# A change to a kernel

A Trainium2 kernel in raw Bass. Each change is traced through the code before it is run; then its result is given, and at the end why.

## The inputs

From the reference program:

~~~python
kernel_name = 'mk_sandwich_d1_jaxref_r4_0d2776'
~~~

The reference program's inputs, by name, type and shape:

~~~text
L0_attn_hidden_states: float32 [1, 2048, 1024]
L0_attn_Wq: float32 [1024, 1024]
L0_attn_Wk: float32 [1024, 1024]
L0_attn_Wv: float32 [1024, 1024]
L0_attn_Wo: float32 [1024, 1024]
L0_ffn_gate_codes: int32 [2752, 1024]
L0_ffn_gate_scales: float32 [2752, 16]
L0_ffn_up_codes: int32 [2752, 1024]
L0_ffn_up_scales: float32 [2752, 16]
L0_ffn_down_codes: int32 [1024, 2752]
L0_ffn_down_scales: float32 [1024, 43]
~~~

## The kernel

This version passes the check below. Parts that the changes do not touch are left out, as marked.

~~~python
from contextlib import ExitStack
import numpy as np
import concourse.bass as bass
from concourse import mybir
from concourse.alu_op_type import AluOpType as ALU
F32 = mybir.dt.float32
F16 = mybir.dt.float16
BF16 = mybir.dt.bfloat16
I32 = mybir.dt.int32
U32 = mybir.dt.uint32
ACT = mybir.ActivationFunctionType
AX_X = mybir.AxisListType.X
P = 128
S = 2048
E = 1024
HEADS = 16
# ... lines 17 to 20 left out
ST = S // P
KT = E // P
CH = 512
SC = S // CH
DV = D + 1
VW = 2 * DV
GW = 2 * P
NG = -(-I // GW)
HALF_TILE = I % P
IP = NG * GW
UNITS = KT * GW // CH
# ... lines 32 to 34 left out
QKV_DOWN = 2.0 ** -20
# ... lines 36 to 57 left out
class Signal:
    def __init__(self, sem, credit=0):
        self.sem, self.credit = sem, credit
    def done(self, item):
        return item + 1 + self.credit
    def room(self, item):
        return item + 1
class Loads:
    def __init__(self, sems, n=1):
        self.sems, self.n = sems, n
    def done(self, use):
        return (use + 1) * (16 * self.n)
class Step:
    def __init__(self, u, turn=None):
        self.u, self.turn = u, turn
    def has(self, k, n):
        return self.turn is not None or 0 <= self.u + k < n
    def item(self, k):
        return self.u + k if self.turn is None else self.turn * 2 + (self.u + k)
    def use(self, k):
        return (self.u + k) // 2 if self.turn is None else self.turn + (self.u + k) // 2
    def slot(self, k):
        return (self.u + k) % 2
def pipeline(eng, step, before, after, n):
    lo = after + after % 2
    hi = n - before - before % 2
    for s in range(-before, lo):
        step(Step(s))
    with eng.Fori(0, (hi - lo) // 2) as turn:
        for u in range(2):
            step(Step(lo + u, turn))
    for s in range(hi, n + after):
        step(Step(s))
class Count:
    def __init__(self, sem, base=0):
        self.sem, self.at = sem, base
# ... lines 94 to 96 left out
def build(nc, x, wq, wk, wv, wo, cos, sin, codes, scales, scales_flat, out):
    ctx = ExitStack()
    with ctx:
        def sb(name, shape, dt, c=ctx):
            return c.enter_context(nc.sbuf_tensor(name, shape, dt))
# ... lines 102 to 105 left out
        def signal(name, credit=0):
            return Signal(sem(name), credit)
        def loads(name, slots=1, n=1):
            return Loads([sem(f"{name}{i}") for i in range(slots)], n)
        qk_dram = nc.dram_tensor("qk_pairs", (2, HEADS, 2, D, S), F16, kind="Internal").ap()
        m_dram = nc.dram_tensor("row_max", (2, ST, P), F16, kind="Internal").ap()
        gu_dram = nc.dram_tensor("first_gate_up", (2, 2, UNITS, P, CH), F16, kind="Internal").ap()
# ... lines 113 to 124 left out
        wfac = sb("wfac", [P, 8], F32)
# ... lines 126 to 134 left out
        Q_, K_, O_, V_, G_, U_, D_ = range(7)
        def col(t, n):
            return t[:, n:n + 1]
        def powers(v, chain, a, b):
# ... lines 139 to 143 left out
            v.reciprocal(wfac[:, a:b], p2[:, a:b]).then_inc(chain.sem, chain.one())
            v.wait_ge(chain.sem, chain.at)
            v.tensor_scalar(wfac[:, a:b], wfac[:, a:b], W_SCALE, None, ALU.mult).then_inc(chain.sem, chain.one())
            v.wait_ge(chain.sem, chain.at)
        def product(v, chain, n, cols, factor):
            v.tensor_scalar(col(coef, n), col(p2, cols[0]), factor, None, ALU.mult).then_inc(chain.sem, chain.one())
            for c in cols[1:]:
                v.wait_ge(chain.sem, chain.at)
                v.tensor_scalar(col(coef, n), col(coef, n), col(p2, c), None, ALU.mult).then_inc(chain.sem, chain.one())
        CHUNK = 2 * P
        GROUP = 4 * CHUNK
        NQ = S // CHUNK
        groups3 = []
        for m in reversed(range(NQ)):
            pieces = [(kt, m * CHUNK, CHUNK) for kt in range(2 * m + 1)] + [(2 * m + 1, m * CHUNK + P, P)]
            for n in range(0, len(pieces), GROUP // CHUNK):
                groups3.append((m, n == 0, n + GROUP // CHUNK >= len(pieces), pieces[n:n + GROUP // CHUNK]))
        NGH = len(groups3)
        PAIR = 2 * NGH
        items = [(qt, c) for qt in reversed(range(ST)) for c in range(-(-(qt + 1) // SC))]
        NI = len(items)
        NX = NI + 1
        assert NX * 2 % 2 == 0 and NQ % 2 == 0
        per_slot = [[] for _ in range(NGH)]
        for k in range(NI):
            per_slot[k * NGH // NI].append(k)
        XLEAD, LAG_PV, P_RING, PT_RING = NGH + 8, 3, 2, 4
        assert PAIR % PT_RING == 0 and PAIR % P_RING == 0
        widths = [sum(w for _, _, w in pieces) for _, _, _, pieces in groups3]
        by_pool = [w > GROUP // 2 for w in widths]
        rank = [sum(by_pool[i] == by_pool[g] for i in range(g)) for g in range(NGH)]
        n_lo = {kind: sum(k == kind for k in by_pool) for kind in (True, False)}
        RING = 3
        FIRST_SLOTS = [4] + [3] * 12
        SECOND_SLOTS = [3, 2, 2] * 5 + [3, 2]
        assert sum(FIRST_SLOTS) == sum(SECOND_SLOTS) == NI
        maxima_in, turn_in = {}, {}
        y = XLEAD + 2
        for head in range(1, HEADS):
            counts = {1: FIRST_SLOTS, 2: SECOND_SLOTS}.get(head, [len(p) for p in per_slot])
            k = 0
            for n in counts:
                maxima_in[y] = [(head, i) for i in range(k, k + n)]
                k, y = k + n, y + 1
            turn_in[y] = head
        assert y == HEADS * NGH
# ... lines 190 to 200 stand in the diff
        s_guard = signal("s_guard")
        s_T = signal("s_T")
        s_m = signal("s_m", 1)
        s_shift = signal("s_shift")
        s_unset = signal("s_unset")
        s_X = signal("s_X")
# ... lines 207 to 212 left out
        def load_ring(sp, head):
            r = head % RING
            sp.dma_start(xq[r][:, :], both(0, head)).then_inc(d_X.sems[r], 16)
            for copy in range(2):
                sp.dma_start(xk[r][copy * D:(copy + 1) * D, :], part_of(1, head, 0)).then_inc(d_X.sems[r], 16)
        def load_low(sp, head):
            u = head % 2
            sp.dma_start(q2[u][0:D, :], part_of(0, head, 0)).then_inc(d_M.sems[u], 16)
            sp.dma_start(k2[u][0:D, :], part_of(1, head, 1)).then_inc(d_M.sems[u], 16)
        def spread_max(sp, head):
            t, u = divmod(head, 2)
            sp.wait_ge(s_m.sem, s_m.done(head))
            sp.dma_start(m_dram[u], m16[:, u, :]).then_inc(d_ms.sems[u], 16)
            sp.wait_ge(d_ms.sems[u], d_ms.done(t + 1))
            sp.dma_start(q2[u][D:P, :], m_dram[u:u + 1].rearrange("a t p -> a (t p)").to_broadcast([D, S])
                         ).then_inc(d_M.sems[u], 16)
        def piece(pe, banks, head, k):
            qt, c = items[k]
            w = min(CH, (qt + 1) * P - c * CH)
            b, r = (head % 2 * NX + k) % 2, head % RING
            diagonal = (qt + 1) * P - c * CH <= CH
            mm = pe.matmul(banks[:, b, 0:w], xq[r][:, qt * P:(qt + 1) * P], xk[r][:, c * CH:c * CH + w],
                           start=True, stop=not diagonal)
            if diagonal:
                mm = pe.matmul(banks[:, b, w - P:w], ident_bf[:, :], mask_bf[:, :], start=False, stop=True)
            mm.then_inc(s_X.sem, 1)
        def maximum(v, banks, head, k):
# ... lines 240 to 242 left out
            v.tensor_reduce(mx[:, qt, c:c + 1], banks[:, (head % 2 * NX + k) % 2, 0:w], AX_X, ALU.max,
                            negate=True).then_inc(s_xr.sem, 1)
        def turn_max(pe, banks, head):
            pe.wait_ge(s_nm.sem, s_nm.done(head))
            pe.transpose(banks[0:ST, (head % 2 * NX + NI) % 2, 0:P], nm[:, head % 2, :], ident[:, :]
                         ).then_inc(s_T.sem, 1)
        def shifted(v, banks, head):
# ... lines 250 to 252 left out
            v.tensor_scalar(m16[:, u, :], banks[0:ST, (u * NX + NI) % 2, 0:P], 1.0 / (D * GUARD),
                            shift[0:ST, 1:2], ALU.mult, ALU.add).then_inc(s_m.sem, 1)
        def row_maxima(v, head):
            v.wait_ge(s_xr.sem, s_xr.done(head * NI + NI - 1))
            v.tensor_reduce(nm[:, head % 2, :], mx[:, :, :], AX_X, ALU.min).then_inc(s_nm.sem, 1)
# ... lines 258 to 279 left out
        with nc.Block() as block:
# ... lines 281 to 302 left out
            def _(v):
# ... lines 304 to 316 left out
                v.tensor_reduce(col(absmax, V_), vmax[:, :], AX_X, ALU.max).then_inc(s_max0.sem, 1)
# ... lines 318 to 322 left out
                v.tensor_scalar(col(coef, 3), col(wfac, G_), 2.0 ** -45, None,
                                ALU.mult).then_inc(s_fac0.sem, 1)
# ... lines 325 to 329 left out
            def _(a):
                a.wait_ge(s_fac0.sem, s_fac0.done(0))
                for k in range(KT):
                    a.activation(wv_pair[:, 0, k, :], wv_f32[:, k, :], ACT.Copy,
                                 scale=col(wfac, V_)).then_inc(s_wvhi.sem, 1)
        c0.close()
        def layernorm_stats(v, chain, parts, st, variance):
            for n, part in enumerate(parts):
                v.bn_stats(st[:, 6 * n:6 * n + 6], part).then_inc(chain.sem, chain.one())
# ... lines 339 to 358 left out
        d_gu = loads("d_gu", 1, 4)
        def dequant_buffers(rows):
            cst, sst = rows[:, 0:2, :].bitcast(I32), rows[:, 2:4, :]
            line, below, above, code7 = rows[:, 4:8, :], rows[:, 8:10, :], rows[:, 10, :], rows[:, 11, :]
            return cst, sst, line, below, above, code7
        def load_unit(sp, buffers, n, slot, m, g, q, doubled=False):
            cst, sst = buffers[0:2]
            sp.wait_ge(s_c7.sem, s_c7.room(n))
            sp.wait_ge(s_w.sem, s_w.room(n))
# ... lines 368 to 398 left out
        def dequantise(v, buffers, n, slot, step):
# ... lines 400 to 420 left out
            else:
                v.wait_ge(s_nf.sem, s_nf.done(n))
                v.tensor_tensor(b, b, sst[:, slot, :], ALU.mult).then_inc(s_w.sem, 1)
# ... lines 424 to 454 left out
        with nc.Block() as block:
# ... lines 456 to 459 left out
            def _(sp):
# ... lines 461 to 463 left out
                def weights(i):
                    sp.wait_ge(s_wm.sem, s_wm.room(i))
                    for m in range(3):
                        sp.dma_start(wst[:, i % 2, m, :], w_parts[m][i]).then_inc(d_ws.sems[i % 2], 16)
# ... lines 468 to 493 left out
            def _(pe):
                pe.sem_inc(s_T1.sem, s_T1.credit)
                def transposes(i, u):
                    pe.wait_ge(s_h.sem, s_h.done(i))
                    pe.wait_ge(s_tlo.sem, s_tlo.room(i))
                    for k in range(KT):
                        mm = pe.transpose(tp[:, u, k, :], ht[:, u, k * P:(k + 1) * P], ident[:, :])
                    mm.then_inc(s_T1.sem, 1)
                def project(i, u):
                    pe.wait_ge(s_tlo.sem, s_tlo.done(i))
                    pe.wait_ge(s_vlo.sem, s_vlo.room(i))
                    for n in range(2):
                        for k in range(KT):
                            for a, b in ((0, 0), (0, 1), (1, 0)):
                                mm = pe.matmul(vp[:, u, n, :], hT[:, a, k, bass.ds(i * P, P)],
# ... lines 509 to 520 left out
            def _(a):
# ... lines 522 to 524 left out
                def v_hi(i, u):
                    a.wait_ge(s_V.sem, s_V.done(i))
                    a.activation(v_rows[:, bass.ds(i, 1), :, 0:D].rearrange("p a h d -> p (a h) d"),
                                 vp[:, u, :, :].rearrange("p n (h d) -> p (n h) d", d=D), ACT.Copy,
                                 scale=QKV_DOWN).then_inc(s_vhi.sem, 1)
                def first_high(n):
# ... lines 531 to 534 left out
                    a.activation(keep[:, n % 2, 0, :], ahead[3][:, n % 2, :], ACT.Copy,
                                 scale=col(wfac, G_ + m)).then_inc(s_whi.sem, 1)
# ... lines 537 to 540 left out
                for i in range(ST):
# ... lines 542 to 553 left out
                    if i == ST - 1:
# ... lines 555 to 557 left out
                        a.activation(wt_pair[:, 0, 0, :, :], wt[:, 0, :, :], ACT.Copy,
                                     scale=col(wfac, Q_)).then_inc(s_wthi.sem, 1)
                    v_hi(i, i % 2)
            @block.vector
            def _(v):
                for s in (s_h, s_wm, s_tlo, s_vlo, s_use, s_w, s_wtlo):
                    v.sem_inc(s.sem, s.credit)
                def weights(i):
                    v.wait_ge(d_ws.sems[i % 2], d_ws.done(i // 2))
                    for m in range(3):
                        mx = v.tensor_reduce(wmax[:, m, i:i + 1], wst[:, i % 2, m, :], AX_X, ALU.max,
                                             apply_absolute_value=True)
                    mx.then_inc(s_wm.sem, 1)
# ... lines 571 to 584 left out
                def part(n, steps):
# ... lines 586 to 601 left out
                def factors():
# ... lines 603 to 612 left out
                    v.scalar_tensor_tensor(out=wt_pair[:, 0, 1, :, :], in0=wt[:, 0, :, :], scalar=col(wfac, Q_),
                                           in1=wt_pair[:, 0, 0, :, :], op0=ALU.mult,
                                           op1=ALU.subtract).then_inc(s_wtlo.sem, 1)
# ... lines 616 to 661 left out
        d_qk = loads("d_qk", 2, 8)
# ... lines 663 to 669 left out
        def store(sp, t, u):
            sp.wait_ge(s_rlo.sem, s_rlo.done((t * 2 + u) * SC + SC - 1))
            for part in range(2):
                for odd in range(2):
                    for h in range(2):
                        r0 = (odd * 2 + h) * HALF
                        sp.dma_start(
                            qk_dram[u, bass.ds(t * 2 + h, 1), part, odd * HALF:(odd + 1) * HALF, :]
                            .rearrange("a r s -> (a r) s"),
                            r_pair[r0:r0 + HALF, u, part, :]).then_inc(d_qk.sems[u], 16)
        FIRST_J = 4
        assert NI <= (2 * KT - FIRST_J) * SC
        with nc.Block() as block:
            @block.sync
            def _(sp):
                for u in range(2):
                    sp.sem_inc(d_qk.sems[u], 16 * 8)
                def load(t, u):
                    sp.wait_ge(s_wtlo.sem, s_wtlo.room(t * 2 + u))
# ... lines 689 to 693 left out
                for t in range(KT):
                    for u in range(2):
# ... lines 696 to 699 left out
                        if (t, u) == (1, 0):
                            for which in range(2):
                                sp.wait_ge(d_qk.sems[which], d_qk.done(1))
# ... lines 703 to 707 left out
            def _(pool):
                pool.memset(k2[0][D:P, :], GUARD).then_inc(s_guard.sem, 1)
            @block.tensor
            def _(pe):
                pe.sem_inc(s_pq.sem, s_pq.credit)
                for t in range(KT):
                    for u in range(2):
                        j = t * 2 + u
                        pe.wait_ge(s_wtlo.sem, s_wtlo.done(j))
                        for c in range(SC):
                            pe.wait_ge(s_t1.sem, s_t1.room(j * SC + c))
                            for k in range(KT):
                                for a, b in ((0, 0), (0, 1), (1, 0)):
                                    mm = pe.matmul(pq[:, c, :], wt_pair[:, u, a, k, :],
                                                   hT[:, b, k, c * CH:(c + 1) * CH],
                                                   start=(k == 0 and a == b), stop=(k == KT - 1 and a == 1))
                            mm.then_inc(s_pq.sem, 1)
# ... lines 725 to 727 left out
                            if 0 <= k < NI:
                                if k >= 2:
                                    pe.wait_ge(s_xr.sem, s_xr.room(k - 1))
# ... lines 731 to 734 left out
            def _(a):
                a.sem_inc(s_rhi.sem, s_rhi.credit)
                def weights(t, u):
                    a.wait_ge(d_wt.sems[u], d_wt.done(t))
                    a.wait_ge(s_pq.sem, s_pq.room((t * 2 + u) * SC + SC - 1))
                    a.activation(wt_pair[:, u, 0, :, :], wt[:, u, :, :], ACT.Copy,
                                 scale=col(wfac, (Q_, K_)[u])).then_inc(s_wthi.sem, 1)
                def swaps(t, u, c):
                    n = (t * 2 + u) * SC + c
                    a.wait_ge(s_pq.sem, s_pq.done(n))
                    a.wait_ge(s_t2.sem, s_t2.room(n))
                    a.activation(swap[0:64, c % 2, :], pq[64:128, c, :], ACT.Copy)
                    a.activation(swap[64:128, c % 2, :], pq[0:64, c, :], ACT.Copy).then_inc(s_sw.sem, 1)
                def hi(t, u, c):
                    a.wait_ge(s_r.sem, s_r.done((t * 2 + u) * SC + c))
                    if c == 0:
                        a.wait_ge(d_qk.sems[u], d_qk.done(t))
                    a.activation(r_pair[:, u, 0, c * CH:(c + 1) * CH], rot[:, c % 2, 0, :], ACT.Copy,
                                 scale=QKV_DOWN).then_inc(s_rhi.sem, 1)
# ... lines 754 to 765 left out
            def _(v):
# ... lines 767 to 770 left out
                v.memset(mx[:, :, :], 2.0 ** 120).then_inc(s_unset.sem, 1)
                v.memset(v_rows[:, :, :, D:DV].rearrange("p t h c -> p (t h) c"), 1.0).then_inc(s_unset.sem, 1)
                v.wait_ge(s_unset.sem, s_unset.done(1))
                v.tensor_scalar(shift[:, 0:1], col(coef, 0), 2.0 ** -60, None, ALU.max).then_inc(s_shift.sem, 1)
                v.wait_ge(s_shift.sem, s_shift.done(0))
                v.reciprocal(shift[:, 1:2], shift[:, 0:1]).then_inc(s_shift.sem, 1)
# ... lines 777 to 781 left out
                def weights(t, u):
                    v.wait_ge(s_wthi.sem, s_wthi.done(t * 2 + u))
                    v.scalar_tensor_tensor(out=wt_pair[:, u, 1, :, :], in0=wt[:, u, :, :],
                                           scalar=col(wfac, (Q_, K_)[u]), in1=wt_pair[:, u, 0, :, :],
                                           op0=ALU.mult, op1=ALU.subtract).then_inc(s_wtlo.sem, 1)
                def tile(t, u, last):
                    for c in range(SC):
                        n = (t * 2 + u) * SC + c
                        tok = slice(c * CH, (c + 1) * CH)
                        v.wait_ge(s_sw.sem, s_sw.done(n))
                        v.wait_ge(s_rlo.sem, s_rlo.room(n))
                        v.tensor_tensor(rot[:, c % 2, 0, :], pq[:, c, :], cos_sb[:, tok],
                                        ALU.mult).then_inc(s_t1.sem, 1)
                        v.tensor_tensor(rot[:, c % 2, 1, :], swap[:, c % 2, :], sin_sb[:, tok],
                                        ALU.mult).then_inc(s_t2.sem, 1)
                        if c == 1 and not last:
                            weights(t + u, 1 - u)
# ... lines 799 to 802 left out
                        k = n - FIRST_J * SC
# ... lines 804 to 810 left out
                        v.scalar_tensor_tensor(out=r_pair[:, u, 1, tok], in0=rot[:, c % 2, 0, :],
                                               scalar=QKV_DOWN, in1=r_pair[:, u, 0, tok], op0=ALU.mult,
                                               op1=ALU.subtract).then_inc(s_rlo.sem, 1)
# ... lines 814 to 818 left out
        c2.close()
        c12.close()
        def n0(u, g):
            return u * NGH + g
        def slots(slot):
            def at_slot(y):
                def at(lag):
                    n = y - lag
                    if not 0 <= n < HEADS * NGH:
                        return None
                    head, g = divmod(n, NGH)
                    return head // 2, head % 2, g
                return at
            for y in range(XLEAD, XLEAD + LAG_PV + HEADS * NGH):
                slot(y, at_slot(y))
# ... lines 834 to 842 stand in the diff
        sx = ps("sx", [P, 2, CH], F32, c3)
        ob = ps("ob", [P, 2, CH], F32, c3)
        s_S = signal("s_S", 1)
        s_P = signal("s_P", 2)
        s_phi = signal("s_phi")
        s_lo = {True: signal("s_lo_pool", 1), False: signal("s_lo_dve", 1)}
        s_PV = signal("s_PV", PT_RING)
        s_rv = signal("s_rv")
        s_o = signal("s_o", 2)
        def low_halves(eng, t, u, g):
# ... lines 853 to 855 left out
            eng.tensor_tensor(pt_pair[:, n0(u, g) % PT_RING, 1, 0:w], probs[:, n0(u, g) % P_RING, 0:w],
                              pt_pair[:, n0(u, g) % PT_RING, 0, 0:w], ALU.subtract
# ... lines 858 to 860 left out
        with nc.Block() as block:
            @block.sync
            def _(sp):
                load_ring(sp, 1)
                store(sp, KT - 1, 1)
                for u in range(2):
                    sp.wait_ge(d_qk.sems[u], d_qk.done(KT))
                sp.wait_ge(s_S.sem, s_S.room(NGH // 4))
                load_low(sp, 1)
                sp.wait_ge(s_S.sem, s_S.room(NGH // 2))
                for head in range(HEADS):
                    if head:
                        spread_max(sp, head)
# ... lines 874 to 879 stand in the diff
            def _(pool):
                for u in range(2):
                    pool.wait_ge(d_qk.sems[u], d_qk.done(KT))
                pool.memset(k2[1][D:P, :], GUARD).then_inc(s_guard.sem, 1)
                pool.wait_ge(s_guard.sem, s_guard.done(1))
                pool.sem_inc(s_lo[True].sem, s_lo[True].credit)
                def slot(y, at):
                    z = at(XLEAD)
                    if z and by_pool[z[2]]:
                        low_halves(pool, *z)
                slots(slot)
            @block.tensor
            def _(pe):
                for s in (s_S, s_PV):
                    pe.sem_inc(s.sem, s.credit)
                def scores(t, u, g):
# ... lines 896 to 900 left out
                    pe.wait_ge(s_P.sem, s_P.room(n))
                    c0, r = 0, (t * 2 + u) % RING
                    for kt, q0, w in pieces:
# ... lines 904 to 906 left out
                        pe.matmul(bank, xk[r][:, keys], xq[r][:, q0:q0 + w], start=True, stop=False)
                        mm = pe.matmul(bank, k2[u][:, keys], q2[u][:, q0:q0 + w], start=False, stop=not diagonal)
                        if diagonal:
                            mm = pe.matmul(st3[:, n0(u, g) % 2, c0:c0 + P], mask_bf[:, :], ident_bf[:, :],
                                           start=False, stop=True)
                        c0 += w
                    mm.then_inc(s_S.sem, 1)
                def item(head, k):
                    if k == 0:
                        pe.wait_ge(d_X.sems[head % RING], d_X.done(head // RING))
                    if k == 1:
                        pe.wait_ge(s_m.sem, s_m.room(head))
                    else:
                        pe.wait_ge(s_xr.sem, s_xr.room(head * NI + max(k - 1, 0)))
                    piece(pe, sx, head, k)
                def times_v(t, u, g, half):
                    m, first, last, pieces = groups3[g]
                    n = (t * 2 + u) * NGH + g
                    if half == 0:
                        pe.wait_ge(s_lo[by_pool[g]].sem, s_lo[by_pool[g]].done(low_index(t, u, g)))
                        if first:
                            pe.wait_ge(s_o.sem, s_o.room((t * 2 + u) * NQ + (NQ - 1 - m)))
# ... lines 929 to 931 left out
                    for b in range(middle) if half == 0 else range(middle, len(blocks)):
# ... lines 933 to 942 left out
                        mm = pe.matmul(ob[:, m % 2, c_out:c_out + DV], p_lo, v_hi_at,
                                       start=False, stop=(kt == 2 * m + tile), skip_group_check=True)
                    if half == 1:
                        mm.then_inc(s_PV.sem, 1)
# ... lines 947 to 962 left out
            def _(a):
                a.sem_inc(s_P.sem, s_P.credit)
                def exponentials(t, u, g):
# ... lines 966 to 968 left out
                    a.wait_ge(s_PV.sem, s_PV.room(n))
                    a.activation(pt_pair[:, n0(u, g) % PT_RING, 0, 0:w], st3[:, n0(u, g) % 2, 0:w], ACT.Exp,
                                 scale=col(coef, 0)).then_inc(s_phi.sem, 1)
                    h2, g2 = (0, g - P_RING) if g >= P_RING else (-1, g - P_RING + NGH)
                    kind = by_pool[g2]
                    a.wait_ge(s_lo[kind].sem, s_lo[kind].done((t * 2 + u + h2) * n_lo[kind] + rank[g2]))
                    a.activation(probs[:, n0(u, g) % P_RING, 0:w], st3[:, n0(u, g) % 2, 0:w], ACT.Exp,
                                 scale=col(coef, 0)).then_inc(s_P.sem, 1)
# ... lines 977 to 982 left out
            def _(v):
                for s in (s_o, s_lo[False]):
                    v.sem_inc(s.sem, s.credit)
                def output(t, u, g):
                    m, _, last, _ = groups3[g]
                    if last:
# ... lines 989 to 991 left out
                        v.reciprocal(rinv[:, m % 2, :].unsqueeze(2), b[:, :, D:DV]).then_inc(s_rv.sem, 1)
                        v.wait_ge(s_rv.sem, s_rv.done(tile))
                        v.tensor_tensor(o_rows[:, 2 * m:2 * m + 2, bass.ds((t * 2 + u) * D, D)], b[:, :, 0:D],
                                        rinv[:, m % 2, :].unsqueeze(2).to_broadcast([P, 2, D]),
                                        ALU.mult).then_inc(s_o.sem, 1)
                def slot(y, at):
# ... lines 998 to 1002 left out
                    for head, k in maxima_in.get(y, []):
                        maximum(v, sx, head, k)
                        if k == NI - 1:
                            row_maxima(v, head)
                    if w:
                        output(*w)
# ... lines 1009 to 1030 stand in the diff
        s_mm = signal("s_mm", 2)
        s_rs = signal("s_rs")
        s_ap = signal("s_ap")
        s_x1 = signal("s_x1", 2)
        s_raw4 = signal("s_raw4")
        s_var4 = signal("s_var4")
# ... lines 1037 to 1041 left out
        s_xn = signal("s_xn", 2)
        s_t5 = signal("s_t5", 2)
        s_xhi = signal("s_xhi")
        s_xlo = signal("s_xlo", 1)
        CHAIN4 = 8
        def scaled_variance(v, st, n, variance):
            v.tensor_scalar(st[:, 13:14], st[:, 13:14], col(coef, n), col(coef, n), ALU.mult, ALU.mult
                            ).then_inc(variance.sem, 1)
        def norm_scale(v, chain, st, n):
            v.tensor_scalar(st[:, 14:15], st[:, 14:15], col(coef, n), None, ALU.mult).then_inc(chain.sem, chain.one())
            v.wait_ge(chain.sem, chain.at)
            return v.tensor_scalar(st[:, 15:16], st[:, 12:13], st[:, 14:15], -1.0, ALU.mult, ALU.mult)
# ... lines 1054 to 1075 stand in the diff
                    if st.has(-1, ST):
                        i, u = st.item(-1), st.slot(-1)
                        sp.wait_ge(s_x1.sem, s_x1.done(i))
# ... lines 1079 to 1085 stand in the diff
            def _(pool):
                with pool.Fori(0, ST // 2) as it:
                    for u in range(2):
                        pool.wait_ge(s_var4.sem, s_var4.done(it * 2 + u))
                        inverse_root(pool, st4[:, u, 0:16], s_eps4, s_root4, it * 2 + u)
                        pool.wait_ge(s_var5.sem, s_var5.done(it * 2 + u))
                        inverse_root(pool, st4[:, u, 16:36], s_eps5, s_root5, it * 2 + u)
            @block.tensor
# ... lines 1094 to 1100 stand in the diff
                        pe.wait_ge(s_ol4.sem, s_ol4.room(i))
                        for k in range(KT):
                            mm = pe.transpose(tp4[:, k, :], o_rows[:, i, k * P:(k + 1) * P], ident[:, :])
                        mm.then_inc(s_t4.sem, 1)
                    if st.has(0, ST):
# ... lines 1106 to 1117 stand in the diff
                        pe.wait_ge(s_xn.sem, s_xn.done(i))
                        pe.wait_ge(s_xlo.sem, s_xlo.room(i))
                        for k in range(KT):
                            mm = pe.transpose(tp5[:, k, :], xn[:, u, k * P:(k + 1) * P], ident[:, :])
                        mm.then_inc(s_t5.sem, 1)
                for n in range(-2, ST + 2):
# ... lines 1124 to 1133 stand in the diff
                        a.wait_ge(s_t5.sem, s_t5.done(i))
                        a.activation(xnT[:, 0, :, bass.ds(i * P, P)], tp5[:, :, :], ACT.Copy
                                     ).then_inc(s_xhi.sem, 1)
                    if st.has(1, ST):
                        i, u = st.item(1), st.slot(1)
                        a.wait_ge(s_t4.sem, s_t4.done(i))
                        a.wait_ge(s_mm.sem, s_mm.room(i))
                        a.activation(oT[:, u, 0, :, :], tp4[:, :, :], ACT.Copy).then_inc(s_ohi.sem, 1)
                    if st.has(-1, ST):
                        i, u = st.item(-1), st.slot(-1)
# ... lines 1144 to 1159 stand in the diff
                        v.wait_ge(s_xhi.sem, s_xhi.done(i))
                        v.tensor_tensor(xnT[:, 1, :, bass.ds(i * P, P)], tp5[:, :, :],
                                        xnT[:, 0, :, bass.ds(i * P, P)], ALU.subtract).then_inc(s_xlo.sem, 1)
                    if st.has(1, ST):
                        i, u = st.item(1), st.slot(1)
                        v.wait_ge(s_ohi.sem, s_ohi.done(i))
                        v.tensor_tensor(oT[:, u, 1, :, :], tp4[:, :, :], oT[:, u, 0, :, :],
                                        ALU.subtract).then_inc(s_ol4.sem, 1)
                    if st.has(-1, ST):
                        i, u = st.item(-1), st.slot(-1)
                        chain = Count(s_c4, i * CHAIN4)
                        s1, s2 = st4[:, u, 0:16], st4[:, u, 16:36]
                        v.wait_ge(s_mm.sem, s_mm.done(i))
                        layernorm_stats(v, chain, (ap4[:, u, 0, :], ap4[:, u, 1, :]), s1, s_raw4)
                        v.wait_ge(s_raw4.sem, s_raw4.done(i))
                        scaled_variance(v, s1, 1, s_var4)
                        v.wait_ge(s_root4.sem, s_root4.done(i))
                        norm_scale(v, chain, s1, 1).then_inc(s_rs.sem, 1)
                        v.wait_ge(d_xr.sems[u], d_xr.done(st.use(-1)))
                        v.wait_ge(s_ap.sem, s_ap.done(i))
                        v.tensor_tensor(xres[:, u, :], ap4[:, u, :, :].rearrange("p n c -> p (n c)"), xres[:, u, :],
                                        ALU.add).then_inc(s_x1.sem, 1)
                        v.wait_ge(s_x1.sem, s_x1.done(i))
                        layernorm_stats(v, chain, (xres[:, u, 0:CH], xres[:, u, CH:E]), s2, s_var5)
                        v.wait_ge(s_root5.sem, s_root5.done(i))
                        v.tensor_scalar(s2[:, 14:15], s2[:, 14:15], H_SCALE, None, ALU.mult).then_inc(chain.sem, chain.one())
                        v.wait_ge(chain.sem, chain.at)
# ... lines 1187 to 1200 stand in the diff
        s_u = signal("s_u", 1)
        s_sg = signal("s_sg")
        s_it = signal("s_it", 2)
        s_ihi = signal("s_ihi")
        s_ilo = signal("s_ilo", 2)
        s_y = signal("s_y", 16)
        s_add = signal("s_add", 4)
        s_z = signal("s_z")
        late = wgu[NG % 2][:, :, :, :].rearrange("p m a c -> p (m a c)").bitcast(F32).rearrange(
# ... lines 1210 to 1216 stand in the diff
        s_raw6 = signal("s_raw6")
        s_var6 = signal("s_var6")
        s_eps6 = signal("s_eps6")
        s_root6 = signal("s_root6")
        s_rs6 = signal("s_rs6")
        s_yn = signal("s_yn", 2)
# ... lines 1223 to 1226 left out
        EVS = 2 * SC
        ADDS = 8 * SC
        def group_events(last):
            ev = []
            r = e = 0
            for c in range(SC):
# ... lines 1233 to 1235 left out
                if c:
                    ev.append(("ADD", c - 1, r))
                    r += 1
            ev.append(("ADD", SC - 1, r))
            if last:
                ev = [(kind, e) for e in range(SC) for kind in ("DQ", "EV")]
                ev += [("EV", 4), ("ADD", 0, 0, SC), ("EV", 5), ("ADD", 1, 0, SC), ("EV", 6), ("ADD", 2, 0, 2),
                       ("EV", 7), ("ADD", 2, 2, SC), ("ADD", 3, 0, SC)]
            return ev
        assert SC == UNITS == 4
        def unit_place(r, par):
            m, q = divmod(r, UNITS)
            cols = slice(q * CH, (q + 1) * CH)
            if m == 0:
                return 2, wd[:, 0, cols], wd[:, 1, cols], q
            return m - 1, wgu[1 - par][:, m - 1, 0, cols], wgu[1 - par][:, m - 1, 1, cols], q
        def short_places(r, par):
            m, q = divmod(r, UNITS)
            hi_all, lo_all = ([wgu[1 - par][:, to, part, q * CH:(q + 1) * CH].rearrange("p (k c) -> p k c", c=GW)
                               for to in range(2)] for part in range(2))
            unit = work[3][:, r % 2, :].rearrange("p (k c) -> p k c", c=GW)
            full, short, up_to = slice(0, P), slice(P, P + HALF_TILE), slice(P + HALF_TILE, GW)
# ... lines 1258 to 1266 left out
        with nc.Block() as block:
# ... lines 1268 to 1306 left out
            def _(pe):
                pe.sem_inc(s_u.sem, s_u.credit)
                pe.sem_inc(s_y.sem, s_y.credit)
                pe.wait_ge(d_gu.sems[0], d_gu.done(0))
                def body(g, par, last, short_next):
                    def gate_up(c, tiles):
                        tok = slice(c * CH, (c + 1) * CH)
                        for t in tiles:
                            e = c * 2 + t
                            pe.wait_ge(s_it.sem, s_it.room(g * EVS + e))
                            if last and t == 1:
                                for k in range(KT):
                                    col0 = k * GW + P
                                    for a, b in ((0, 0), (0, 1), (1, 0)):
                                        mm = pe.matmul(gp[:, 1, 0, :], wgu[par][:, 0, a, col0:col0 + P],
                                                       xnT[:, b, k, tok], start=(k == 0 and a == b),
                                                       stop=(k == KT - 1 and a == 1))
                                mm.then_inc(s_u.sem, 1)
                                continue
                            for m, s in ((0, s_g), (1, s_u)):
                                for k in range(KT):
# ... lines 1328 to 1330 left out
                                    for a, b in ((0, 0), (0, 1), (1, 0)):
                                        mm = pe.matmul(gp[:, e % 2, m, :], wgu[par][:, m, a, col0:col0 + P],
                                                       xnT[:, b, k, tok], start=(k == 0 and a == b),
                                                       stop=(k == KT - 1 and a == 1))
                                mm.then_inc(s.sem, 1)
                    def down(c, rows):
                        pe.wait_ge(s_ilo.sem, s_ilo.done(g * EVS + (c * 2 + 1)))
                        for j in rows:
                            for n in range(2):
                                d = c * 8 + j * 2 + n
                                pe.wait_ge(s_add.sem, s_add.room(g * ADDS + d))
                                for t in range(2):
                                    if d < 2:
                                        pe.wait_ge(s_wlo.sem, s_wlo.done(g * PER + (LEAD + t * 2 + n)))
                                    if last and t == 1:
                                        for b in range(2):
                                            mm = pe.matmul(yp[:, d % 4, :], inter[:, c % 2, 0, 1, j * P:(j + 1) * P],
# ... lines 1348 to 1350 left out
                                    for a, b in ((0, 0), (0, 1), (1, 0)):
                                        mm = pe.matmul(yp[:, d % 4, :], inter[:, c % 2, a, t, j * P:(j + 1) * P],
                                                       wd[:, b, t * E + n * CH:t * E + (n + 1) * CH],
                                                       start=(t == 0 and a == b), stop=(t == 1 and a == 1))
                                mm.then_inc(s_y.sem, 1)
# ... lines 1356 to 1376 left out
            def _(a):
                def body(g, par, last, short_next):
# ... lines 1379 to 1392 left out
                    def inter_high(e):
                        a.wait_ge(s_it.sem, s_it.done(g * EVS + e))
                        a.wait_ge(s_y.sem, s_y.room(g * ADDS + (e // 2 * 8 + 7)))
# ... lines 1396 to 1408 left out
                    for kind, at, *unit in group_events(last):
                        r = (None if last else unit[0]) if kind == "ADD" else at
                        if kind == "EV" and last and at % 2 == 1:
                            a.wait_ge(s_u.sem, s_u.done(g * EVS + at))
                            a.wait_ge(s_ilo.sem, s_ilo.room(g * EVS + at))
                            a.activation(sg[HALF_TILE:P, 1, :], gp[0:HALF_TILE, 1, 0, :], ACT.Silu,
                                         scale=coef[0:HALF_TILE, 2:3]).then_inc(s_sg.sem, 1)
                            high(before)
                            before = ("EV", at)
                        elif kind == "EV":
                            a.wait_ge(s_g.sem, s_g.done(g * EVS + (at // 2 if last else at)))
                            a.wait_ge(s_ilo.sem, s_ilo.room(g * EVS + at))
# ... lines 1421 to 1438 left out
                def norm_rows(i):
                    u = i % 2
                    a.wait_ge(s_rs6.sem, s_rs6.done(i))
                    a.wait_ge(s_out.sem, s_out.room(i))
                    a.activation(yn[:, u, :], y_rows[:, i, :], ACT.Identity, bias=st6[:, u, 15:16],
                                 scale=st6[:, u, 14:15]).then_inc(s_yn.sem, 1)
# ... lines 1445 to 1579 left out
~~~

## The check

Each version is built for the chip and then run in the instruction-level simulator with its race detector on. The run must end, and the outputs must be finite and agree with the reference within bounds. A version can fail by a data race, a semaphore race, a deadlock, NaN or inf, wrong values, a read of memory that it has not written, or a refusal by the build. The simulator fills memory that was never written with NaN and refuses most reads of bytes that still belong to an earlier tile.

## Change 1, to the kernel above

~~~diff
--- before.py
+++ after.py
@@ -190,11 +190,12 @@
         c23 = ctx.enter_context(ExitStack())
         head0 = sb("head0", [P, 4, S], F16, c23)
         xq, xk, q2, k2 = ([head0[:, n, :]] for n in range(4))
-        mx = sb("mx", [P, ST, SC], F32, c23)
-        nm = sb("nm", [P, 2, ST], F32, c23)
-        shift = sb("shift", [P, 2], F32, c23)
-        m16 = sb("m16", [ST, 2, P], F16, c23)
-        rinv = sb("rinv", [P, 2, 2], F32, c23)
+        maxima = sb("maxima", [P, 2 * P], F32, c23)
+        mx = maxima[:, 0:ST * SC].rearrange("p (t c) -> p t c", t=ST)
+        nm = maxima[:, 64:64 + 2 * ST].rearrange("p (u t) -> p u t", u=2)
+        shift = maxima[:, 96:98]
+        rinv = maxima[:, 98:102].rearrange("p (u j) -> p u j", u=2)
+        m16 = maxima[0:ST, P:2 * P].bitcast(F16).rearrange("p (u q) -> p u q", u=2)
         d_X = loads("d_X", RING, 3)
         d_M = loads("d_M", 2, 3)
         d_ms = loads("d_ms", 2)
@@ -834,9 +835,16 @@
         c3 = ctx.enter_context(ExitStack())
         probs = sb("probs", [P, P_RING, GROUP], F32, c3)
         pt_pair = sb("pt_pair", [P, PT_RING, 2, GROUP], F16, c3)
-        for r in range(1, RING):
-            xq.append(sb(f"xq{r}", [P, S], F16, c3))
-            xk.append(sb(f"xk{r}", [P, S], F16, c3))
+        ring = sb("ring", [P, RING - 1, 2, S], F16, c3)
+        for r in range(RING - 1):
+            xq.append(ring[:, r, 0, :])
+            xk.append(ring[:, r, 1, :])
+        wo_ahead = sb("wo_ahead", [P, 2, S], F16, c3)
+        wo_raw = [t.bitcast(F32) for t in (head0[:, 2, :], head0[:, 3, :], wo_ahead[:, 0, :], wo_ahead[:, 1, :],
+                                           ring[:, 0, 0, :], ring[:, 0, 1, :], ring[:, 1, 0, :], ring[:, 1, 1, :])]
+        assert RING == 3 and (HEADS - 3) % RING == 1 and (HEADS - 2) % RING == 2 and KT == 8
+        d_wo = loads("d_wo", 2, 4)
+        wo_v = wo.rearrange("(k p) n -> p k n", p=P)
         q2.append(sb("q2_1", [P, S], F16, c3))
         k2.append(sb("k2_1", [P, S], F16, c3))
         st3 = ps("st3", [P, 2, GROUP], F32, c3)
@@ -874,6 +882,10 @@
                         sp.wait_ge(s_S.sem, s_S.room(head * NGH))
                     if head + 2 < HEADS:
                         load_ring(sp, head + 2)
+                    else:
+                        early = head == HEADS - 2
+                        for k in (2, 3, 4, 5) if early else (0, 1, 6, 7):
+                            sp.dma_start(wo_raw[k], wo_v[:, k, :]).then_inc(d_wo.sems[0 if early else 1], 16)
                     if head and head + 1 < HEADS:
                         load_low(sp, head + 1)
             @block.gpsimd
@@ -1009,22 +1021,23 @@
                 slots(slot)
         c3.close()
         c23.close()
-        wgu = [sb("wgu0", [P, 2, 2, KT * GW], F16)]
         c4 = ctx.enter_context(ExitStack())
+        oT = sb("oT", [P, 2, 2, KT, P], F16, c4)
+        xres = sb("xres", [P, 2, E], F32, c4)
+        st4 = sb("st4", [P, 2, P], F32, c4)
         wo_pair = sb("wo_pair", [P, 2, KT, E], F16, c4)
-        xres = sb("xres", [P, 2, E], F32, c4)
-        oT = sb("oT", [P, 2, 2, KT, P], F16, c4)
+        wgu_first = sb("wgu_first", [P, 2, 2, KT * GW], F16, c4)
         xn = sb("xn", [P, 2, E], F32, c4)
-        st4 = sb("st4", [P, 2, 36], F32, c4)
+        room = wgu_first[:, :, :, :].rearrange("p m a c -> p (m a c)").bitcast(F32).rearrange("p (k e) -> p k e", e=E)
+        raw4 = [xres[:, 0, :], xres[:, 1, :], xn[:, 0, :], xn[:, 1, :]] + [room[:, k, :] for k in range(4)]
         tp4 = ps("tp4", [P, KT, P], F32, c4)
         ap4 = ps("ap4", [P, 2, 2, CH], F32, c4)
         tp5 = ps("tp5", [P, KT, P], F32, c4)
-        d_wo = loads("d_wo", 2)
         d_xr = loads("d_xr", 2)
         d_x1 = loads("d_x1", 2)
         s_c4 = sem("s_c4")
         s_wohi = signal("s_wohi")
-        s_wolo = signal("s_wolo", 2)
+        s_wolo = signal("s_wolo")
         s_t4 = signal("s_t4", 1)
         s_ohi = signal("s_ohi")
         s_ol4 = signal("s_ol4", 1)
@@ -1054,22 +1067,14 @@
         with nc.Block() as block:
             @block.sync
             def _(sp):
-                wo_v = wo.rearrange("(k p) n -> p k n", p=P)
                 for u in range(2):
                     sp.sem_inc(d_x1.sems[u], 16)
-                for k in range(KT):
-                    if k == KT - 1:
-                        for m in range(2):
-                            for part in range(2):
-                                sp.dma_start(wgu[0][:, m, part, :].rearrange("p (q c) -> p q c", c=CH),
-                                             gu_dram[m, part].rearrange("q p c -> p q c")).then_inc(d_gu.sems[0], 16)
-                    sp.wait_ge(s_wolo.sem, s_wolo.room(k))
-                    sp.dma_start(xres[:, k % 2, :], wo_v[:, k, :]).then_inc(d_wo.sems[k % 2], 16)
-                sp.wait_ge(s_wolo.sem, s_wolo.done(KT - 1))
                 def load(st):
                     i, u = st.item(1), st.slot(1)
                     sp.wait_ge(d_x1.sems[u], d_x1.done(st.use(1)))
                     sp.wait_ge(s_xn.sem, s_xn.room(i))
+                    if i < 2:
+                        sp.wait_ge(s_wolo.sem, s_wolo.done(i))
                     sp.dma_start(xres[:, u, :], x_tiles[bass.ds(i, 1)].rearrange("a p e -> p (a e)")
                                  ).then_inc(d_xr.sems[u], 16)
                 def step(st):
@@ -1079,7 +1084,14 @@
                         sp.dma_start(x1_dram[bass.ds(i * P, P), :], xres[:, u, :]).then_inc(d_x1.sems[u], 16)
                     if st.has(1, ST):
                         load(st)
-                pipeline(sp, step, 2, 2, ST)
+                for n in range(-2, ST + 2):
+                    step(Step(n))
+                    if n == 2:
+                        sp.wait_ge(s_wolo.sem, s_wolo.done(KT - 1))
+                        for m in range(2):
+                            for part in range(2):
+                                sp.dma_start(wgu_first[:, m, part, :].rearrange("p (q c) -> p q c", c=CH),
+                                             gu_dram[m, part].rearrange("q p c -> p q c")).then_inc(d_gu.sems[0], 16)
                 for u in range(2):
                     sp.wait_ge(d_x1.sems[u], d_x1.done(ST // 2))
             @block.gpsimd
@@ -1094,7 +1106,11 @@
             def _(pe):
                 for s in (s_t4, s_mm, s_t5):
                     pe.sem_inc(s.sem, s.credit)
-                pe.wait_ge(s_wolo.sem, s_wolo.done(KT - 1))
+                def product(u, n, k):
+                    for a, b in ((0, 0), (0, 1), (1, 0)):
+                        mm = pe.matmul(ap4[:, u, n, :], oT[:, u, a, k, :], wo_pair[:, b, k, n * CH:(n + 1) * CH],
+                                       start=(k == 0 and a == b), stop=(k == KT - 1 and a == 1))
+                    return mm
                 def step(st):
                     if st.has(1, ST):
                         i = st.item(1)
@@ -1106,12 +1122,15 @@
                         i, u = st.item(0), st.slot(0)
                         pe.wait_ge(s_ol4.sem, s_ol4.done(i))
                         pe.wait_ge(s_x1.sem, s_x1.room(i))
-                        for n in range(2):
+                        if i == 0:
                             for k in range(KT):
-                                for a, b in ((0, 0), (0, 1), (1, 0)):
-                                    mm = pe.matmul(ap4[:, u, n, :], oT[:, u, a, k, :],
-                                                   wo_pair[:, b, k, n * CH:(n + 1) * CH],
-                                                   start=(k == 0 and a == b), stop=(k == KT - 1 and a == 1))
+                                pe.wait_ge(s_wolo.sem, s_wolo.done(k))
+                                for n in range(2):
+                                    mm = product(u, n, k)
+                        else:
+                            for n in range(2):
+                                for k in range(KT):
+                                    mm = product(u, n, k)
                         mm.then_inc(s_mm.sem, 1)
                     if st.has(-2, ST):
                         i, u = st.item(-2), st.slot(-2)
@@ -1124,10 +1143,12 @@
                     step(Step(n))
             @block.scalar
             def _(a):
-                for k in range(KT):
-                    a.wait_ge(d_wo.sems[k % 2], d_wo.done(k // 2))
-                    a.activation(wo_pair[:, 0, k, :], xres[:, k % 2, :], ACT.Copy,
-                                 scale=col(wfac, O_)).then_inc(s_wohi.sem, 1)
+                def weights(tiles):
+                    for k in tiles:
+                        a.activation(wo_pair[:, 0, k, :], raw4[k], ACT.Copy, scale=col(wfac, O_)
+                                     ).then_inc(s_wohi.sem, 1)
+                for n in range(2):
+                    a.wait_ge(d_wo.sems[n], d_wo.done(0))
                 def step(st):
                     if st.has(-3, ST):
                         i = st.item(-3)
@@ -1144,16 +1165,21 @@
                         a.wait_ge(s_rs.sem, s_rs.done(i))
                         a.activation(ap4[:, u, :, :], ap4[:, u, :, :], ACT.Identity,
                                      bias=st4[:, u, 15:16], scale=st4[:, u, 14:15]).then_inc(s_ap.sem, 1)
-                pipeline(a, step, 2, 3, ST)
+                weights(range(2))
+                for n in range(-2, ST + 3):
+                    step(Step(n))
+                    if n == -1:
+                        weights(range(2, KT))
             @block.vector
             def _(v):
-                for s in (s_wolo, s_ol4, s_x1, s_xn, s_xlo):
+                for s in (s_ol4, s_x1, s_xn, s_xlo):
                     v.sem_inc(s.sem, s.credit)
-                for k in range(KT):
-                    v.wait_ge(s_wohi.sem, s_wohi.done(k))
-                    v.scalar_tensor_tensor(out=wo_pair[:, 1, k, :], in0=xres[:, k % 2, :], scalar=col(wfac, O_),
-                                           in1=wo_pair[:, 0, k, :], op0=ALU.mult,
-                                           op1=ALU.subtract).then_inc(s_wolo.sem, 1)
+                def weights(tiles):
+                    for k in tiles:
+                        v.wait_ge(s_wohi.sem, s_wohi.done(k))
+                        v.scalar_tensor_tensor(out=wo_pair[:, 1, k, :], in0=raw4[k], scalar=col(wfac, O_),
+                                               in1=wo_pair[:, 0, k, :], op0=ALU.mult,
+                                               op1=ALU.subtract).then_inc(s_wolo.sem, 1)
                 def step(st):
                     if st.has(-3, ST):
                         i = st.item(-3)
@@ -1187,14 +1213,20 @@
                         v.wait_ge(s_t5.sem, s_t5.room(i))
                         v.tensor_scalar(xn[:, u, :], xres[:, u, :], s2[:, 12:13], s2[:, 14:15], ALU.subtract,
                                         ALU.mult).then_inc(s_xn.sem, 1)
-                pipeline(v, step, 2, 3, ST)
+                weights(range(2))
+                for n in range(-2, ST + 3):
+                    step(Step(n))
+                    if n == -1:
+                        weights(range(2, KT))
         c4.close()
         c5 = ctx.enter_context(ExitStack())
-        wgu.append(sb("wgu1", [P, 2, 2, KT * GW], F16, c5))
+        wgu1 = sb("wgu1", [P, 2, 2, KT * GW], F16, c5)
+        st6 = sb("st6", [P, 2, P], F32, c5)
+        work = dequant_buffers(sb("dequant", [P, 12, CH], F32, c5))
+        inter = sb("inter", [P, 2, 2, 2, CH], F16, c5)
+        wgu = [sb("wgu0", [P, 2, 2, KT * GW], F16, c5), wgu1]
         wd = sb("wd", [P, 2, 2 * E], F16, c5)
-        inter = sb("inter", [P, 2, 2, 2, CH], F16, c5)
         sg = sb("sg", [P, 2, CH], F32, c5)
-        work = dequant_buffers(sb("dequant", [P, 12, CH], F32, c5))
         gp = ps("gp", [P, 2, 2, CH], F32, c5)
         yp = ps("yp", [P, 4, CH], F32, c5)
         s_g = signal("s_g")
@@ -1210,7 +1242,6 @@
             "p (b e) -> p b e", e=E)
         X1_RING = 4
         x1t, yn = late, work[2].rearrange("p (u n) c -> p u (n c)", u=2)
-        st6 = sb("st6", [P, 2, 16], F32, c5)
         d_x1l = loads("d_x1l", X1_RING)
         d_out = loads("d_out", X1_RING)
         s_c6 = sem("s_c6")
~~~

### Trace

1. The diff, in order.
 - `maxima` replaces `mx`, `nm`, `shift`, `rinv` and `m16` (SBUF, c23).
 - c3: `ring`, `wo_ahead`, the list `wo_raw`, and `d_wo` with n=4. `q2_1` and `k2_1` stay after them.
 - SP in phase 3: eight `wo` loads at heads 14 and 15.
 - c4: new order `oT, xres, st4, wo_pair, wgu_first, xn`. `raw4` names xres, xn and room. `s_wolo` loses its credit.
 - SP in phase 4: the wo loads are gone, the x load waits on `s_wolo`, the pipeline is unrolled, and the gate/up load moves to n == 2.
 - PE: `product`, with a per-k wait for i == 0.
 - ACT and DVE: `weights(range(2))`, then the rest after n == -1.
 - c5: new order `wgu1, st6, dequant, inter, wgu0, wd, sg`.

2. Do the views in `maxima` overlap? `mx` takes fp32 columns 0..63, `nm` 64..95, `shift` 96..97, `rinv` 98..101. `m16` takes 128..255 on 16 partitions, 128 fp32 = 256 fp16 = 2 x 128. All are disjoint, and the size is 1024 bytes per partition. The F16 bitcast starts at an aligned byte. This closes.

3. Do the early wo loads hit live ring slots? `s_S` has credit 1, so `s_S.room(head * NGH)` = head*NGH + 1 means that all scores of earlier heads are done.
 - At head 14, k = 2..5 go to `wo_ahead` and ring slot 1. Slot 1 held head 13 (13 % 3 = 1), which is finished.
 - At head 15, k = 0, 1 go to `q2[0]` and `k2[0]`, used by head 14, and 6, 7 go to slot 2, also head 14 (14 % 3 = 2). Head 14 is finished.
 - Head 15 uses slot 0 and `q2[1]`/`k2[1]`, which are untouched.
 The Trainium skill's page "TensorE: Matmul & The Clock Gate" states that matmuls complete in program order, so the increment on a group's last matmul covers its predecessors. No race here.

4. `d_wo`: four DMAs per semaphore, so `done(0)` = 64. `sems[0]` gets k = 2, 3, 4, 5 and `sems[1]` gets k = 0, 1, 6, 7. Four times 16 each is the full count, so all data has landed when ACT passes both waits.

5. Who writes the bytes that `raw4` reads? No DMA in phase 4 writes `raw4`. It names xres, xn and `wgu_first`, while the DMAs wrote through `wo_raw` into c23 and c3 tensors that were closed. The read works only if the addresses coincide. Take X as the base of `head0`, bytes per partition, with allocation in code order after the earlier scopes are closed.
 - Phase 3: head0 is 4*2048*2 = 16384, at 0..16384, and its parts 2 and 3 are at 8192 and 12288.
 - maxima is 1024, at 16384..17408.
 - probs is 2*1024*4 = 8192, at 17408..25600.
 - pt_pair is 4*2*1024*2 = 16384, at 25600..41984.
 - ring is 2*2*2048*2 = 16384, at 41984..58368.
 - wo_ahead is 8192, at 58368..66560.
 - q2_1 is 66560..70656 and k2_1 is 70656..74752.

6. Phase 4 from the same base.
 - oT is 2*2*8*128*2 = 8192, at 0..8192.
 - xres is 8192, at 8192..16384.
 - st4 is 1024, at 16384..17408.
 - wo_pair is 2*8*1024*2 = 32768, at 17408..50176.
 - wgu_first is 16384, at 50176..66560.
 - xn is 8192, at 66560..74752.
 Both scopes end at 74752.

7. Compare tile by tile.
 - raw4[0] and raw4[1] at 8192 and 12288 match wo_raw[0] and wo_raw[1].
 - raw4[2] and raw4[3] are xn at 66560 and 70656. Tiles 2 and 3 were loaded to wo_ahead at 58368 and 62464. At 66560 and 70656 lie `q2_1` and `k2_1`.
 - raw4[4] and raw4[5] are room 0 and 1 at 50176 and 54272, where tiles 6 and 7 lie (ring slot 2).
 - raw4[6] and raw4[7] are at 58368 and 62464, where tiles 2 and 3 lie.
 - Tiles 4 and 5, at 41984..50176, lie under the tail of wo_pair.
 So six of eight tiles are mismatched, by exactly the 8192 bytes of `q2_1` plus `k2_1`, which come after the ring instead of before it. Could a left-out tensor of 8192 bytes between `maxima` and `probs` restore the match? Lines left out might hold one, but the printed lines show none, and c2 and c12 are closed just before c3.

8. What do the wrong bytes give? `a.activation(wo_pair[:, 0, k, :], raw4[k], ACT.Copy, scale=col(wfac, O_))` with k = 2 and 3 reads pairs of fp16 as one fp32. They are q and k of head 15, the broadcast row maxima and the GUARD rows. The high fp16 of a pair becomes the fp32 exponent: an fp16 of 8 (0x4800) reads as about 1.3e5, and one of 512 (0x6000) as about 3.7e19. Once scaled by `wfac` these pass the fp16 range of 65504, so the high half becomes inf, and the low half `in0 * scalar - inf` becomes -inf. The products of `product` then mix inf with both signs into NaN. With small q and k their own rows would only give wrong values. A simulator check on bytes that belong to an earlier tensor would refuse the same read.

9. Remaining synchronisation. `s_wolo` without credit: done(7) = 8 after eight weights, and PE takes done(k) = k + 1 in order for i == 0. `n * CH` and k nesting interleaves two groups in ap4[:, u, 0] and ap4[:, u, 1], each a 2 KiB bank of its own, so `start` clears only its own bank.

10. Deadlock? ACT runs `weights(range(2))`, then step(-2) and step(-1), then weights 2..7. DVE does the same. Apart from the credits given at block start, PE's transposes of tile 0 at n = -1 need only `o_rows`, and the ACT and DVE halves of step(-1) need only `s_t4` and `s_ohi`. PE's product for i = 0 at n = 0 then finds the remaining weights coming. SP's load for i = 0 waits for done(0) and i = 1 for done(1), both given early, and that covers the reads of xres 0 and 1. xn is first written by DVE after its weights. The gate/up load waits for done(KT - 1) = 8, after every read of room. No cycle shows.

11. c5: wgu1 16384, st6 1024, dequant 24576, inter 8192 sum to 50176, so wgu0 lands on wgu_first. That match holds, although it too crosses a scope.

12. Weighing: the certain fault on every schedule is the address mismatch of step 7, met at `weights(range(2, KT))` in phase 4. It reads fp16 leftovers as fp32 weights. Overflow to inf and then NaN is the likeliest form, with plain wrong values or a refused stale read as the alternatives.

Verdict before the run: it produces NaN or inf (chance of passing: 17 in 100).

### Result

The version read memory that it had not written, or went out of bounds.

~~~text
RuntimeError: Attempt to read data for sbuf tensor xres (id: 41) accessed memory that's potentially conflicting with
  - head0 (line 101, 
~~~

## Trying a fix

The message, cut after "line 101,", refuses a read through `xres` (id 41) of bytes still held by `head0`. ACT's first copy, k = 0, reads `raw4[0]`, a view of `xres`, but SP wrote tile 0 through `head0[:, 2, :]`, so matching addresses are not enough. The new `raw4` line sets this off. Tiles 2 to 7 have the same slip, six of them also at wrong addresses, and so has `wgu0`, loaded through `wgu_first`. The repair tried here keeps each allocation alive from DMA to reader and gives later tensors views of it. With `probs`, `pt_pair`, `q2_1` and `k2_1` in one 32768-byte block, `wo_pair` fits there and the ring stays intact. The ring then moves, and as a precaution its first load is put behind the last `r_pair` stores, in case they share those bytes.

~~~diff
--- before.py
+++ after.py
@@ -833,12 +833,13 @@
             for y in range(XLEAD, XLEAD + LAG_PV + HEADS * NGH):
                 slot(y, at_slot(y))
+        under = sb("under", [P, 8, S], F16)
+        ring = sb("ring", [P, RING - 1, 2, S], F16)
+        wo_ahead = sb("wo_ahead", [P, 2, S], F16)
         c3 = ctx.enter_context(ExitStack())
-        probs = sb("probs", [P, P_RING, GROUP], F32, c3)
-        pt_pair = sb("pt_pair", [P, PT_RING, 2, GROUP], F16, c3)
-        ring = sb("ring", [P, RING - 1, 2, S], F16, c3)
+        probs = under[:, 0:2, :].rearrange("p n c -> p (n c)").bitcast(F32).rearrange("p (r c) -> p r c", c=GROUP)
+        pt_pair = under[:, 2:6, :].rearrange("p r (h c) -> p r h c", c=GROUP)
         for r in range(RING - 1):
             xq.append(ring[:, r, 0, :])
             xk.append(ring[:, r, 1, :])
-        wo_ahead = sb("wo_ahead", [P, 2, S], F16, c3)
         wo_raw = [t.bitcast(F32) for t in (head0[:, 2, :], head0[:, 3, :], wo_ahead[:, 0, :], wo_ahead[:, 1, :],
                                            ring[:, 0, 0, :], ring[:, 0, 1, :], ring[:, 1, 0, :], ring[:, 1, 1, :])]
@@ -846,6 +847,6 @@
         d_wo = loads("d_wo", 2, 4)
         wo_v = wo.rearrange("(k p) n -> p k n", p=P)
-        q2.append(sb("q2_1", [P, S], F16, c3))
-        k2.append(sb("k2_1", [P, S], F16, c3))
+        q2.append(under[:, 6, :])
+        k2.append(under[:, 7, :])
         st3 = ps("st3", [P, 2, GROUP], F32, c3)
         sx = ps("sx", [P, 2, CH], F32, c3)
@@ -870,8 +871,8 @@
             @block.sync
             def _(sp):
-                load_ring(sp, 1)
                 store(sp, KT - 1, 1)
                 for u in range(2):
                     sp.wait_ge(d_qk.sems[u], d_qk.done(KT))
+                load_ring(sp, 1)
                 sp.wait_ge(s_S.sem, s_S.room(NGH // 4))
                 load_low(sp, 1)
@@ -1021,14 +1022,13 @@
                 slots(slot)
         c3.close()
-        c23.close()
         c4 = ctx.enter_context(ExitStack())
-        oT = sb("oT", [P, 2, 2, KT, P], F16, c4)
-        xres = sb("xres", [P, 2, E], F32, c4)
-        st4 = sb("st4", [P, 2, P], F32, c4)
-        wo_pair = sb("wo_pair", [P, 2, KT, E], F16, c4)
-        wgu_first = sb("wgu_first", [P, 2, 2, KT * GW], F16, c4)
-        xn = sb("xn", [P, 2, E], F32, c4)
-        room = wgu_first[:, :, :, :].rearrange("p m a c -> p (m a c)").bitcast(F32).rearrange("p (k e) -> p k e", e=E)
-        raw4 = [xres[:, 0, :], xres[:, 1, :], xn[:, 0, :], xn[:, 1, :]] + [room[:, k, :] for k in range(4)]
+        oT = head0[:, 0:2, :].rearrange("p u (a k c) -> p u a k c", a=2, c=P)
+        xres = head0[:, 2:4, :].rearrange("p u c -> p (u c)").bitcast(F32).rearrange("p (u e) -> p u e", e=E)
+        st4 = maxima[:, :].rearrange("p (u c) -> p u c", u=2)
+        wo_pair = under[:, :, :].rearrange("p n c -> p (n c)").rearrange("p (b k e) -> p b k e", b=2, e=E)
+        assert KT * GW == S
+        wgu_first = ring
+        xn = wo_ahead[:, :, :].rearrange("p u c -> p (u c)").bitcast(F32).rearrange("p (u e) -> p u e", e=E)
+        raw4 = wo_raw
         tp4 = ps("tp4", [P, KT, P], F32, c4)
         ap4 = ps("ap4", [P, 2, 2, CH], F32, c4)
@@ -1221,10 +1221,11 @@
         c4.close()
         c5 = ctx.enter_context(ExitStack())
-        wgu1 = sb("wgu1", [P, 2, 2, KT * GW], F16, c5)
-        st6 = sb("st6", [P, 2, P], F32, c5)
-        work = dequant_buffers(sb("dequant", [P, 12, CH], F32, c5))
-        inter = sb("inter", [P, 2, 2, 2, CH], F16, c5)
-        wgu = [sb("wgu0", [P, 2, 2, KT * GW], F16, c5), wgu1]
-        wd = sb("wd", [P, 2, 2 * E], F16, c5)
+        wgu1 = head0[:, :, :].rearrange("p (m a) c -> p m a c", m=2)
+        st6 = st4
+        work = dequant_buffers(under[:, 0:6, :].rearrange("p n c -> p (n c)").bitcast(F32).rearrange(
+            "p (r c) -> p r c", c=CH))
+        inter = under[:, 6:8, :].rearrange("p u (a t c) -> p u a t c", a=2, c=CH)
+        wgu = [ring, wgu1]
+        wd = wo_ahead
         sg = sb("sg", [P, 2, CH], F32, c5)
         gp = ps("gp", [P, 2, 2, CH], F32, c5)
~~~

Each weight tile is read through the allocation its DMA wrote, and the gate/up load keeps its owner into the last phase. The last phase still needs 78848 bytes, counting `sg`, so space should not grow. Waits already separate raw reads from reuse by x loads, `xn` and gate/up. Risks are left-out tensor operations that a view may not accept, `c23` now staying open with some left-out tensor in it, and a hidden ordering fault. Chance of passing: 72 in 100.

The patched version passed the check.

The run confirms that shared allocations remove the refusal; the patched version was not run on a chip. It is a cure that keeps the early loads. The cause presents "six of them also at wrong addresses" as settled, but that assumes allocation in code order and no left-out tensor in between. Moving `load_ring(sp, 1)` behind the `d_qk` waits rests on a guess at where `r_pair` lies. It gives up the overlap of that load with the last stores, and no run tested it alone.

## Why change 1 failed

The section "The check" gives the rule: the simulator refuses most reads of bytes that still belong to an earlier tensor. By the trace's count of addresses, that held here even where the two views start at the same byte. Before the change the `wo` DMAs wrote `xres` itself, inside phase 4, and `wgu0` was one tensor for its load and its readers.

For the `xres` tiles alone the addresses appear to match, and if they do, a chip would read the right bytes there. For the other six it would read wrong ones if allocation follows code order and no left-out line allocates a tensor in between, which no printed line settles; not run.

The trace in hindsight. The forecast named NaN; the run ended earlier, at a refused read that step 8 gave only as an alternative. Step 5 saw that the reads go through new names.

Step 5, "The read works only if the addresses coincide", reads as if a match sufficed: by the count of steps 5 and 6 `xres` coincides with parts 2 and 3 of `head0`, and it was refused. Its "No DMA in phase 4 writes `raw4`" is false: the x load writes `xres` and the gate/up load `wgu_first`, after these reads.

Step 12 picks the wrong fault as the certain one. The address mismatch of tiles 2 to 7 would be met at `weights(range(2, KT))`, but the refused tensor `xres` is `raw4[0]` and `raw4[1]`, read before that in `weights(range(2))`. Step 8 likewise tied the refusal to the read of k = 2 and 3.

Step 11 let `wgu0` pass on matching addresses, though it is loaded as `wgu_first` and read under a new name, which the same rule would refuse (the failing run did not get that far); the patched version uses `ring` for both.

Steps 6 and 7 recount correctly but assume in-order allocation, and step 8 guesses values. Neither is settled by the runs.

To carry over. When a change loads data through one tensor and reads it through another allocated after the first scope closes, check the name and lifetime first: this simulator refuses most such reads, even where addresses match. Then add up the addresses, since a mismatch is a real fault as well.
